# A change to a kernel

A Trainium2 kernel in raw Bass. Each change is traced through the code before it is run; then its result is given, and at the end why.

## The inputs

From the reference program:

~~~python
kernel_name = 'mk_conv_seq_d2_conv_nchw96_r4_8a7427'
~~~

The reference program's inputs, by name, type and shape:

~~~text
x: float32 [32, 24, 56, 56]
L0_conv_conv_w: float32 [24, 1, 7, 7]
L0_conv_conv_b: float32 [24]
L0_conv_ln_g: float32 [24]
L0_conv_ln_b: float32 [24]
L0_conv_w1: float32 [24, 96]
L0_conv_b1: float32 [96]
L0_conv_w2: float32 [96, 24]
L0_conv_b2: float32 [24]
L0_conv_layer_scale: float32 [24, 1, 1]
L1_conv_fc1_w: float32 [24, 24]
L1_conv_fc1_b: float32 [24]
L1_conv_fc1_s: float32 [24]
L1_conv_fc1_t: float32 [24]
L1_conv_ew: float32 [48, 48]
L1_conv_eb: float32 [48]
L1_conv_es: float32 [48]
L1_conv_et: float32 [48]
L1_conv_fc2_w: float32 [24, 48]
L1_conv_fc2_b: float32 [24]
L1_conv_fc2_s: float32 [24]
L1_conv_fc2_t: float32 [24]
~~~

## The kernel

This version passes the check below. Parts that the changes do not touch are left out, as marked.

~~~python
import concourse.bass as bass
import concourse.mybir as mybir
from contextlib import ExitStack
B, C, HW = 32, 24, 56
F = 4 * C
O = 2 * C
KS = 7
PAD = KS // 2
WS = 8
NN = WS * WS
NB = 8
IMG = HW * HW
CHAN = C * IMG
G = 4
Q = B // (2 * G)
SR = WS
L = SR * HW
NS = HW // SR
NI = Q * NS
NSTEP = 2 * NI
WX = HW // WS
NBLK = 4
LB = L // NBLK
NU = NI * WX
GR = 64 + O
W2 = HW // 2
NSH = (KS + 1) // 2
NCB = 4
ICH = B // 2
# ... lines 30 to 36 stand in the diff
                  ("keep", 1), ("one", 1),
                  ("w1", F), ("w2", 32), ("ls_row", 32), ("ln_g", 1), ("ln_b", 1), ("b1", 1), ("b2", 1), ("ls", 1),
                  ("conv_b", C),
                  ("fc1", 128), ("s1", 1), ("b1f", 1), ("t1", 1),
                  ("edge_p", G * O), ("edge_a", O), ("edge_b", O), ("edge_t", O), ("es_row", O),
                  ("fc2", 64), ("s2_row", 64), ("s2", 1), ("b2f", 1), ("t2", 1)):
# ... lines 43 to 45 left out
def build(nc, x, zfilt, params, out):
# ... lines 47 to 49 left out
    with ctx:
        def sb(name, shape, dt=F32):
            return ctx.enter_context(nc.sbuf_tensor(name, shape, dt))
        def sem(name):
            return ctx.enter_context(nc.semaphore(name))
        def at_least(eng, s, count):
            if isinstance(count, int) and count <= 0:
                return
            eng.wait_ge(s, count)
        conv_d = nc.dram_tensor("conv_d", (C, 2, HW, B, W2), F32, kind="Internal").ap()
        x1_d = nc.dram_tensor("x1_d", (NI, G, 2 * C, L), F32, kind="Internal").ap()
        idx_d = nc.dram_tensor("idx_d", (2 * WX, 128, G * NB), U16, kind="Internal").ap()
        par = sb("par", [128, NCOL])
        def P(name):
            a, n = COLS[name]
            return par[:, a:a + n]
# ... lines 66 to 74 left out
        sq = sb("sq", [128, L])
        hcs = sb("hcs", [128, NBUF, L])
# ... lines 77 to 80 left out
        hn = sb("hn", [128, 2, L])
        gl = flat[0:F, 0:2 * G * L].rearrange("p (k g l) -> p k g l", k=2, g=G)
        hr = flat[:, 2 * G * L:(2 * G + 2 * NH) * L].rearrange("p (a l) -> p a l", l=L)
# ... lines 84 to 89 left out
        wp = sb("wp", [128, 2, 2, O])
        wq = sb("wq", [128, O])
        ws = sb("ws", [128, O])
        f2 = sb("f2", [128, 64])
        c2 = sb("c2", [128, 1])
        identb = sb("identb", [128, 128], BF)
        nidentb = sb("nidentb", [128, 128], BF)
        negb = sb("negb", [128, 2, NN], BF)
# ... lines 98 to 104 stand in the diff
        sq2 = sb("sq2", [128, 2 * L])
        nv = sb("nv", [128, WX * G])
        hsq = sb("hsq", [128, WX * G])
# ... lines 108 to 111 left out
        idxb = sb("idxb", [128, 2, NN, G, NB], U16)
        onehot = sb("onehot", [128, 2, NN, G, NB], BF)
        pb = sb("pb", [128, 2, 3, G, O], BF)
        gel = sb("gel", [GR, 2, G, NN, NB])
        top = sb("top", [GR, 2, G, NN])
        og = sb("og", [GR, 2, G, WX, NN])
        bank = ctx.enter_context(nc.psum_tensor("bank", [128, 8, 512], F32))
        par_in, zeroed, mhalf_set = sem("par_in"), sem("zeroed"), sem("mhalf_set")
        ready, lnb_dot, edge_set = sem("ready"), sem("lnb_dot"), sem("edge_set")
        conv_in = [sem(f"conv_in{i}") for i in range(NCB)]
        conv_dup, conv_zeroed, toep_zeroed = sem("conv_dup"), sem("conv_zeroed"), sem("toep_zeroed")
        conv_mm = sem("conv_mm")
        conv_evac_a, conv_evac_v = sem("conv_evac_a"), sem("conv_evac_v")
        conv_out = [sem(f"conv_out{i}") for i in range(NCB)]
        h_in = [sem(f"h_in{i}") for i in range(NH)]
        x_in = [sem(f"x_in{i}") for i in range(2)]
        x1_out = [sem(f"x1_out{i}") for i in range(2)]
        ctr_d, var_d, mm1_d, mm2_d = sem("ctr_d"), sem("var_d"), sem("mm1_d"), sem("mm2_d")
        sq_d, gelu_d, ve_d, pow_d, hn_d, x1_dn = (sem("sq_d"), sem("gelu_d"), sem("ve_d"), sem("pow_d"), sem("hn_d"),
                                                  sem("x1_dn"))
        hcs_d, rse_d, rb_d = sem("hcs_d"), sem("rse_d"), sem("rb_d")
        s = {}
        for name in ("fc1_mm", "y_done", "ysq_done", "norm_mm", "nv_done", "rn_done", "hrn_done", "rne_done", "rn_mm", "rnt_done",
                     "xa_done", "xs_done", "dist_mm", "p_mm", "hi_done", "res1_mm", "mid_done", "res2_mm", "lo_done",
                     "t8_done", "idx_done", "onehot_done", "gat_mm", "self_mm", "selfg_done", "gel_done", "top_done",
                     "og_done", "fc2_mm", "fin_done"):
            s[name] = sem("g_" + name)
        x1t_in = [sem(f"x1t_in{i}") for i in range(2)]
        x1r_in = [sem(f"x1r_in{i}") for i in range(2)]
        final_out = [sem(f"final_out{i}") for i in range(2)]
        idx_out = sem("idx_out")
        idx_in = [sem(f"idx_in{i}") for i in range(2)]
# ... lines 144 to 150 stand in the diff
        block = ctx.enter_context(nc.Block())
        @block.sync
        def _(sp):
            def load_channel(c, b):
                sp.dma_start(xrow[b][0:HW, :, PAD:PAD + HW], x[:, c, :, :].rearrange("b h w -> h b w")
                             ).then_inc(conv_in[b], 16)
                for pi, po, s0, kx0 in ((0, 0, 0, 0), (1, 1, 0, 0), (1, 0, 0, 1), (0, 1, 1, 1)):
# ... lines 158 to 160 left out
                    sp.dma_start(toep[b][64 * pi:64 * pi + HW, s0:s0 + n, 64 * po:64 * po + HW], band
                                 ).then_inc(conv_in[b], 16)
            def store_channel(c, b):
                sp.wait_ge(conv_evac_a, c + 1)
                sp.wait_ge(conv_evac_v, c + 1)
                for p in range(2):
                    sp.dma_start(conv_d[c, p, :, :, :].rearrange("h b v -> h (b v)"), cvo[b][64 * p:64 * p + HW, :]
                                 ).then_inc(conv_out[b], 16)
            for b in range(NCB):
                sp.wait_ge(conv_zeroed, b + 1)
                sp.wait_ge(toep_zeroed, b + 1)
                load_channel(b, b)
                if b == 1:
                    sp.dma_start(par[:, :], params).then_inc(par_in, 16)
            with sp.Fori(0, C // NCB - 1) as j:
                for b in range(NCB):
                    sp.wait_ge(conv_mm, NCB * j + (b + 1))
# ... lines 178 to 181 left out
            for b in range(NCB):
                sp.wait_ge(conv_out[b], 32 * (C // NCB))
            sp.wait_ge(zeroed, 1)
# ... lines 185 to 199 left out
            def store_x1(i, b):
                sp.wait_ge(x1_dn, 2 * (i + 1))
# ... lines 202 to 218 left out
            def load_iter(i, b):
                at_least(sp, s["fc1_mm"], 2 * (i - 1))
                for g in range(G):
                    sp.dma_start(x1t[32 * g:32 * g + C, b, :, :],
                                 x1_d[i, g, :, :].rearrange("(u c) l -> c u l", u=2)).then_inc(x1t_in[b], 16)
            def load_res(i, b):
                at_least(sp, s["fin_done"], 2 * (i - 1))
                for p in range(2):
                    sp.dma_start(x1r[64 * p:64 * p + 2 * C, b, :, :], x1_d[i, p:G:2, :, :].rearrange("a c l -> c a l")
                                 ).then_inc(x1r_in[b], 16)
            def store_iter(i, b):
                q, st = i // NS, i % NS
                sp.wait_ge(s["fin_done"], 2 * (i + 1))
                for p in range(2):
                    for u in range(2):
                        dst = out[bass.ds(8 * q + (2 * p + u), 2, 4), :, bass.ts(st, SR), :]
                        sp.dma_start(dst.rearrange("a c h w -> c a (h w)"), outs[64 * p + C * u:64 * p + C * u + C, b, :, :]
                                     ).then_inc(final_out[b], 16)
            def pass_idx(m, r):
                k = r % 2
                sp.wait_ge(s["idx_done"], G * (m + 1))
                sp.dma_start(idx_d[r % (2 * WX), :, :], idx[:, k, :, :].rearrange("p s k -> p (s k)")
                             ).then_inc(idx_out, 16)
                sp.wait_ge(idx_out, 16 * (m + 1))
                for h in range(2):
                    half = idx_d[r % (2 * WX), NN * h:NN * h + NN, :]
                    spread = bass.AP(tensor=half.tensor, offset=half.offset, ap=[[0, NN], [1, NN * G * NB]])
                    sp.dma_start(idxb[NN * h:NN * h + NN, k, :, :, :].rearrange("p i s k -> p (i s k)"), spread
                                 ).then_inc(idx_in[k], 16)
            for b in range(2):
                sp.wait_ge(x1_out[b], 16 * G * (NI // 2 - 1))
                load_iter(b, b)
                store_x1(NI - 2 + b, b)
            for b in range(2):
# ... lines 253 to 278 stand in the diff
        @block.gpsimd
        def _(pool):
            for b in range(NCB):
# ... lines 282 to 285 left out
            for t in (ht, xt):
                last = nc.gpsimd.memset(t[:, :, :], 0.0)
            last.then_inc(zeroed, 1)
            pool.wait_ge(mhalf_set, 1)
            def inv_std(m):
                pool.wait_ge(ve_d, m + 1)
                at_least(pool, rse_d, m)
                nc.gpsimd.tensor_tensor(rs[:, :], ve[:, :], mhalf[0:LB, 0:NBLK * G], ALU.pow).then_inc(pow_d, 1)
            inv_std(0)
            with pool.Fori(1, NSTEP) as m:
                inv_std(m)
            def inv_norm(i):
# ... lines 298 to 325 stand in the diff
            def conv_leave(j, b):
                act.wait_ge(conv_mm, NCB * j + (b + 1))
                at_least(act, conv_out[b], 32 * j)
                nc.scalar.activation(cvo[b][:, 0:CL], bank[0:KC, 2 * b, 0:CL], ACT.Identity,
# ... lines 330 to 333 left out
            with act.Fori(1, C // NCB) as j:
                for b in range(NCB):
                    conv_leave(j, b)
            def square(m, r):
                act.wait_ge(ctr_d, m + 1)
                nc.scalar.activation(sq[:, :], bank[:, 0, 0:L], ACT.Square).then_inc(sq_d, 1)
                at_least(act, hn_d, m - NBUF + 1)
                nc.scalar.copy(hcs[:, r % NBUF, :], bank[:, 0, 0:L]).then_inc(hcs_d, 1)
            def gelu(m, r):
                at_least(act, mm2_d, m - 1)
                for g in range(G):
                    act.wait_ge(mm1_d, G * m + (g + 1))
                    nc.scalar.activation(gl[:, r % 2, g, :], bank[0:F, 3 + g, 0:L], ACT.Gelu, bias=b1s[:, 0:1],
# ... lines 347 to 352 left out
                square(m + 3, m + 3)
                gelu(m, m)
            with act.Fori(1, NSTEP // NBUF - 1) as j:
# ... lines 356 to 385 stand in the diff
                               ).then_inc(done, 1)
            def edge_gelu(n, k, t):
                act.wait_ge(s["gat_mm"], G * n + (t + 1))
                if t == 0:
                    at_least(act, s["top_done"], n - 1)
# ... lines 391 to 452 stand in the diff
                nc.vector.memset(toep[b][:, :, :], 0.0).then_inc(toep_zeroed, 1)
            nc.vector.memset(bank[:, 0:7, L:512], 0.0)
            def duplicate(j, b):
# ... lines 456 to 458 left out
            def conv_leave(j, b):
                dve.wait_ge(conv_mm, NCB * j + (b + 1))
                at_least(dve, conv_out[b], 32 * j)
                nc.vector.tensor_scalar(cvo[b][:, CL:2 * CL], bank[0:KC, 2 * b + 1, 0:CL],
# ... lines 463 to 490 left out
            nc.vector.tensor_tensor(ws[:, :], P("edge_a"), P("es_row"), ALU.mult).then_inc(edge_set, 1)
            dve.wait_ge(edge_set, 1)
            nc.vector.tensor_tensor(wq[:, :], wq[:, :], P("es_row"), ALU.mult)
            nc.vector.tensor_tensor(ws[:, :], ws[:, :], P("edge_t"), ALU.add).then_inc(edge_set, 1)
            dve.wait_ge(edge_set, 2)
            nc.vector.tensor_tensor(wq[:, :], wq[:, :], P("edge_t"), ALU.add)
            nc.vector.tensor_tensor(f2[:, :], P("fc2"), P("s2_row"), ALU.mult)
# ... lines 498 to 500 left out
            nc.vector.tensor_copy(negb[:, :, :], P("negi").unsqueeze(1).broadcast_to([128, 2, NN])).then_inc(ready, 1)
            dve.wait_ge(ready, 1)
            dve.wait_ge(zeroed, 1)
            def add_eps(m):
                dve.wait_ge(var_d, m + 1)
                at_least(dve, pow_d, m)
                nc.vector.tensor_scalar(ve[:, :], bank[0:LB, 2, 0:NBLK * G], 1e-5, None, ALU.add).then_inc(ve_d, 1)
# ... lines 508 to 518 left out
            def residual(m, r, old):
                dve.wait_ge(mm2_d, m + 1)
                dve.wait_ge(x_in[r % NBUF // 2], 16 * G * (old + 1))
                at_least(dve, x1_out[r % NBUF // 2], 16 * G * old)
                nc.vector.scalar_tensor_tensor(x1o[:, r % NBUF, :], bank[:, 7, 0:L], b2s[:, 0:1],
                                               xt[:, r % NBUF, :], ALU.add, ALU.add).then_inc(x1_dn, 1)
            def mlp_slot(m, r, old, first=False):
                end = NSTEP if isinstance(m, int) else 1 << 30
                now = m if isinstance(m, int) else 0
                if now + 1 < end:
                    normalise(m + 1, r + 1)
                if not first:
                    residual(m - 1, (r - 1) % NBUF, old)
# ... lines 532 to 541 left out
            for m in range(NBUF):
                mlp_slot(m, m, 0, first=m == 0)
            mlp_slot(NBUF, 0, 0)
# ... lines 545 to 551 stand in the diff
                nc.vector.tensor_scalar(hsq[:, :], bank[:, bk, 0:WX * G], -0.5, None, ALU.mult).then_inc(s["nv_done"], 1)
            def spread_norm(i):
                dve.wait_ge(s["rn_done"], i + 1)
                at_least(dve, s["rn_mm"], 2 * i)
                nc.vector.tensor_tensor(hsq[:, :], hsq[:, :], rn[:, :], ALU.mult).then_inc(s["hrn_done"], 1)
                nc.vector.tensor_copy(rne[:, :, :, 0:C].rearrange("p w g c -> p (w g) c"),
                                      rn[:, :].unsqueeze(2).broadcast_to([128, WX * G, C]))
                dve.wait_ge(s["hrn_done"], i + 1)
# ... lines 560 to 566 stand in the diff
            def find8(m, k):
                for t in range(G):
                    nc.vector.max_index(idx[:, k, t, :], t8[:, k, t, :], dist_of(t)).then_inc(s["idx_done"], 1)
            def make_onehot(m, k, half):
                dve.wait_ge(idx_in[k], 32 * (half + 1))
                nc.vector.tensor_scalar(onehot[:, k, :, :, :].rearrange("p i s k -> p (i s k)"),
                                        idxb[:, k, :, :, :].rearrange("p i s k -> p (i s k)"), P("row_j"), None,
                                        ALU.is_equal).then_inc(s["onehot_done"], 1)
            def reduce(n, k):
                dve.wait_ge(s["gel_done"], G * (n + 1))
                nc.vector.tensor_reduce(top[:, k, :, :], gel[:, k, :, :, :], axis=mybir.AxisListType.X, op=ALU.max
                                        ).then_inc(s["top_done"], 1)
            def with_self(n, k, i, wx, b):
                dve.wait_ge(s["top_done"], n + 1)
                if wx == 0:
                    dve.wait_ge(s["selfg_done"], G * (i + 1))
                here = og[:, b, :, wx, :]
                nc.vector.tensor_tensor(here, here, top[:, k, :, :], ALU.max).then_inc(s["og_done"], 1)
            def final(i, b, old, a):
                dve.wait_ge(s["fc2_mm"], 2 * (2 * i + (a + 1)))
# ... lines 587 to 619 stand in the diff
                if m == NSTEP - 2:
                    norms(0, EARLY[0])
# ... lines 622 to 641 stand in the diff
            def conv_channel(j, b):
                pe.wait_ge(conv_dup, NCB * j + (b + 1))
                at_least(pe, conv_evac_a, NCB * j + (b - NCB + 1))
                at_least(pe, conv_evac_v, NCB * j + (b - NCB + 1))
                for sh in range(NSH):
                    for ch in range(2):
                        last = mm(bank[0:KC, 2 * b + ch, 0:CL].rearrange("p (b v) -> p b v", v=W2), toep[b][:, sh, :],
                                  xrow[b][0:KC, ICH * ch:ICH * (ch + 1), 2 * sh:2 * sh + HW - 1:2],
                                  start=sh == 0, stop=sh == NSH - 1)
                last.then_inc(conv_mm, 1)
            for b in range(NCB):
                conv_channel(0, b)
            with pe.Fori(1, C // NCB) as j:
# ... lines 655 to 659 left out
            mm(bank[0:F, 6, 0:1], P("w1")[0:C, :], P("ln_b")[0:C, :], start=True, stop=True).then_inc(lnb_dot, 1)
            pe.wait_ge(ready, 1)
            pe.wait_ge(zeroed, 1)
            def centre(m, r, old):
                b = r // 2 % NH
                pe.wait_ge(h_in[b], 16 * G * (old + 1))
# ... lines 666 to 670 left out
            def variance(m):
                pe.wait_ge(sq_d, m + 1)
                at_least(pe, ve_d, m)
                for k in range(NBLK):
                    last = mm(bank[0:LB, 2, G * k:G * k + G], sq[:, LB * k:LB * k + LB], P("mean4"), start=True, stop=True)
                last.then_inc(var_d, 1)
            def turn_std(m, r):
                pe.wait_ge(rse_d, m + 1)
                at_least(pe, hn_d, m)
                for k in range(NBLK):
                    last = mm(bank[:, 1, LB * k:LB * k + LB], rse[:, r % 2, k, :, :].rearrange("p g c -> p (g c)"),
                              P("ident")[0:LB, 0:LB], start=True, stop=True)
                last.then_inc(rb_d, 1)
# ... lines 684 to 689 left out
            def contract(m, r):
                at_least(pe, x1_dn, m)
                pe.wait_ge(gelu_d, G * (m + 1))
                for g in range(G):
                    last = mm(bank[32 * g:32 * g + 32, 7, 0:L], w2s[:, :], gl[:, r % 2, g, :], start=True, stop=True)
                last.then_inc(mm2_d, 1)
            def mlp_slot(m, r, j, first=False):
                end = NSTEP if isinstance(m, int) else 1 << 30
                now = m if isinstance(m, int) else 0
# ... lines 699 to 712 left out
            for m in range(2 * NH):
                mlp_slot(m, m, 0, first=m == 0)
# ... lines 715 to 764 stand in the diff
                    pe.wait_ge(s["xs_done"], 2 * i + 1)
                if wx == 4:
# ... lines 767 to 785 stand in the diff
                                  wp[:, r, :, :].rearrange("p a o -> p (a o)"), start=u == 0, stop=False,
                                  skip_group_check=True)
                last.then_inc(s["p_mm"], 1)
            def subtract(n, k, part, waits, done):
                pe.wait_ge(waits, n + 1)
                mm(bank[:, 3, 0:G * O], nidentb[:, :], pb[:, k, part, :, :].rearrange("p g o -> p (g o)"),
                   start=False, stop=part == 1, skip_group_check=True).then_inc(done, 1)
            def node(n, b, wx):
                at_least(pe, s["gel_done"], G * n)
                for u in range(2):
                    for g in range(G):
# ... lines 797 to 879 stand in the diff
    from concourse import mybir as mb
    from concourse.bass_utils import run_bass_kernel_spmd
    a = {k: np.asarray(v) for k, v in inputs.items()}
    par = np.zeros((128, NCOL), np.float32)
    def P(name):
        at, n = COLS[name]
        return par[:, at:at + n]
    for g in range(G):
# ... lines 888 to 890 left out
        P("norm4")[r, g] = 1.0
    P("ident")[:] = np.eye(128)
    for u in range(2):
        r = slice(NN * u, NN * u + NN)
        P("negi")[r] = NEG * np.eye(NN)
        P("row_j")[r, 0] = np.arange(NN)
    w1, w2 = a["L0_conv_w1"], a["L0_conv_w2"]
    fc1, ew, fc2 = a["L1_conv_fc1_w"], a["L1_conv_ew"], a["L1_conv_fc2_w"]
# ... lines 899 to 935 left out
~~~

## The check

Each version is built for the chip and then run in the instruction-level simulator with its race detector on. The run must end, and the outputs must be finite and agree with the reference within bounds. A version can fail by a data race, a semaphore race, a deadlock, NaN or inf, wrong values, a read of memory that it has not written, or a refusal by the build. The simulator fills memory that was never written with NaN and refuses most reads of bytes that still belong to an earlier tile.

## Change 1, to the kernel above

~~~diff
--- before.py
+++ after.py
@@ -30,7 +30,7 @@
 KC = 64 + HW
 ZL = 2 * HW - 1
 NEG = -16384.0
-TAKEN = 2.0 ** 100
+NY = 3
 COLS = {}
 _at = 0
 for _name, _n in (("center", 128), ("mean4", G), ("norm4", G), ("ident", 128), ("negi", NN), ("row_j", 1),
@@ -98,7 +98,7 @@
         x1t = ht[:, :, :].rearrange("p (b u) l -> p b u l", b=2)
         x1r = xt[:, :, :].rearrange("p (b u) l -> p b u l", b=2)
         outs = x1o[:, :, :].rearrange("p (b u) l -> p b u l", b=2)
-        yb = sb("yb", [128, 2, WX, 2, NN])
+        yb = sb("yb", [128, NY, WX, 2, NN])
         xa = sb("xa", [128, 2, WX, 2, NN])
         rnt = sb("rnt", [128, WX, 2, NN])
         xs = sb("xs", [128, 2, WX, 2, NN])
@@ -144,7 +144,8 @@
         CL = ICH * W2
         EARLY = (0, 2)
         EB = (0, 1, 5, 6)
-        DB = (2, 4)
+        DB = 2
+        MA, MB = 7, 4
         ORDER = (0, 3, 2, 1)
         def window(r, a):
             return 2 * a if r == 0 else 3 - 2 * a
@@ -253,26 +254,21 @@
                 load_res(b, b)
             for b in range(2):
                 sp.wait_ge(x1_out[b], 16 * G * (NI // 2))
-            def sp_slot(n, i, r, more=True, store=True, last=False, ahead3=True):
-                wx, b = r % WX, r // WX
-                if more and wx == 0:
-                    load_iter(i + 2, b)
-                if store and wx == 3:
-                    store_iter(i - 1, 1 - b)
-                if store and not last and wx == 3:
-                    load_res(i + 1, 1 - b)
-                if ahead3:
-                    pass_idx(n + 3, r + 3)
+            def sp_slot(n):
+                i, wx = divmod(n, WX)
+                if wx == 0 and i + 3 < NI:
+                    load_iter(i + 3, (i + 3) % 2)
+                if wx == 3 and i >= 1:
+                    store_iter(i - 1, (i - 1) % 2)
+                    if i + 1 < NI:
+                        load_res(i + 1, (i + 1) % 2)
+                if n + 3 < NU:
+                    pass_idx(n + 3, (n + 3) % (2 * WX))
+            load_iter(2, 0)
             for n in range(3):
                 pass_idx(n, n)
-            for r in range(2 * WX):
-                sp_slot(r, r // WX, r, store=r >= WX)
-            with sp.Fori(1, NI // 2 - 1) as j:
-                for r in range(2 * WX):
-                    sp_slot(2 * WX * j + r, 2 * j + r // WX, r)
-            for r in range(2 * WX):
-                n = NU - 2 * WX + r
-                sp_slot(n, NI - 2 + r // WX, r, more=False, last=r >= WX, ahead3=n + 3 < NU)
+            for n in range(NU):
+                sp_slot(n)
             store_iter(NI - 1, 1)
             for b in range(2):
                 sp.wait_ge(final_out[b], 64 * (NI // 2))
@@ -298,28 +294,18 @@
                 pool.wait_ge(s["nv_done"], i + 1)
                 at_least(pool, s["rne_done"], i)
                 nc.gpsimd.tensor_tensor(rn[:, :], nv[:, :], mhalf[:, :], ALU.pow).then_inc(s["rn_done"], 1)
-            def scale_y(i, b, k):
+            def scale_y(i, k):
                 lo, hi = ((0, 4), (4, WX))[k]
                 pool.wait_ge(s["rnt_done"], 2 * i + (k + 1))
+                b, y = i % 2, i % NY
                 nc.gpsimd.tensor_tensor(xa[:, b, lo:hi, :, :].rearrange("p w u i -> p (w u i)"),
                                         rnt[:, lo:hi, :, :].rearrange("p w u i -> p (w u i)"),
-                                        yb[:, b, lo:hi, :, :].rearrange("p w u i -> p (w u i)"), ALU.mult
+                                        yb[:, y, lo:hi, :, :].rearrange("p w u i -> p (w u i)"), ALU.mult
                                         ).then_inc(s["xa_done"], 1)
-            def pool_slot(n, i, r, pre=True):
-                wx, b = r % WX, r // WX
-                if pre and wx == 1:
-                    inv_norm(i + 1)
-                if pre and wx == 2:
-                    scale_y(i + 1, (b + 1) % 2, 0)
-                    scale_y(i + 1, (b + 1) % 2, 1)
-            inv_norm(0)
-            for k in range(2):
-                scale_y(0, 0, k)
-            with pool.Fori(0, NI // 2 - 1) as j:
-                for r in range(2 * WX):
-                    pool_slot(2 * WX * j + r, 2 * j + r // WX, r)
-            for n in range(NU - 2 * WX, NU):
-                pool_slot(n, n // WX, n % (2 * WX), pre=n // WX + 1 < NI)
+            for i in range(NI):
+                inv_norm(i)
+                for k in range(2):
+                    scale_y(i, k)
         @block.scalar
         def _(act):
             act.wait_ge(par_in, 16)
@@ -356,30 +342,31 @@
                 for r in range(NBUF):
                     square(NBUF * j + (r + 3), r + 3)
                     gelu(NBUF * j + r, r)
-            def make_y(i, b, u, banks=(7, 7)):
+            def make_y(i, u, where):
                 act.wait_ge(s["fc1_mm"], 2 * i + (u + 1))
-                nc.scalar.activation(yb[:, b, :, u, :], bank[:, banks[u], 0:L].rearrange("p (w i) -> p w i", w=WX),
+                nc.scalar.activation(yb[:, i % NY, :, u, :], bank[:, where, 0:L].rearrange("p (w i) -> p w i", w=WX),
                                      ACT.Identity, bias=c1[:, 0:1],
                                      scale=P("s1")).then_inc(s["y_done"], 1)
-            def square_y(i, b):
+            def square_y(i):
                 act.wait_ge(s["y_done"], 2 * (i + 1))
-                nc.scalar.activation(sq2[:, :], yb[:, b, :, :, :].rearrange("p w u i -> p (w u i)"), ACT.Square
+                nc.scalar.activation(sq2[:, :], yb[:, i % NY, :, :, :].rearrange("p w u i -> p (w u i)"), ACT.Square
                                      ).then_inc(s["ysq_done"], 1)
-            def take_norm(i, k, banks=(7, 7)):
+            def take_norm(i, k, where):
                 lo, hi = ((0, 4), (4, WX))[k]
                 act.wait_ge(s["rn_mm"], 2 * i + (k + 1))
                 nc.scalar.copy(rnt[:, lo:hi, :, :].rearrange("p w u i -> p (w u i)"),
-                               bank[:, banks[k], 0:(hi - lo) * 2 * NN]).then_inc(s["rnt_done"], 1)
-            def stationary(i, b, k):
+                               bank[:, where, 0:(hi - lo) * 2 * NN]).then_inc(s["rnt_done"], 1)
+            def stationary(i, k):
                 lo, hi = ((0, 4), (4, WX))[k]
+                b = i % 2
                 act.wait_ge(s["xa_done"], 2 * i + (k + 1))
                 nc.scalar.activation(xs[:, b, lo:hi, :, :].rearrange("p w u i -> p (w u i)"),
                                      xa[:, b, lo:hi, :, :].rearrange("p w u i -> p (w u i)"), ACT.Identity,
                                      bias=P("one"), scale=P("keep")).then_inc(s["xs_done"], 1)
-            def self_gelu(i, b, x):
+            def self_gelu(i, x):
                 act.wait_ge(s["self_mm"], G * i + (x + 1))
-                nc.scalar.activation(og[:, b, x, :, :].rearrange("p w i -> p (w i)"), bank[0:GR, 7, 0:L], ACT.Gelu
-                                     ).then_inc(s["selfg_done"], 1)
+                nc.scalar.activation(og[:, i % 2, x, :, :].rearrange("p w i -> p (w i)"),
+                                     bank[0:GR, MB if x == 0 else MA, 0:L], ACT.Gelu).then_inc(s["selfg_done"], 1)
             def split(n, k, part, waits, done):
                 act.wait_ge(waits, n + 1)
                 nc.scalar.copy(pb[:, k, part, :, :].rearrange("p g o -> p (g o)"), bank[:, 3, 0:G * O]
@@ -391,62 +378,58 @@
                 x = ORDER[t]
                 nc.scalar.activation(gel[:, k, x, :, :].rearrange("p i k -> p (i k)"), bank[0:GR, EB[x], :], ACT.Gelu
                                      ).then_inc(s["gel_done"], 1)
-            def act_slot(n, i, j, r, gather=True, ahead1=True, pre=True, early=True):
-                wx, b, k = r % WX, r // WX, r % 2
-                bn = (b + 1) % 2
+            def act_slot(n):
+                i, wx = divmod(n, WX)
+                k = n % 2
+                gather, ahead1 = n >= 0, -1 <= n < NU - 1
                 if ahead1:
                     split(n + 1, 1 - k, 0, s["p_mm"], s["hi_done"])
-                if pre and wx == 0:
-                    make_y(i + 1, bn, 1)
-                    square_y(i + 1, bn)
-                if pre and wx == 3:
-                    take_norm(i + 1, 1)
-                if pre and wx == 4:
-                    self_gelu(i + 1, bn, 0)
-                if pre and wx == 5:
-                    self_gelu(i + 1, bn, 2)
                 if gather:
                     edge_gelu(n, k, 0)
                     edge_gelu(n, k, 1)
-                    edge_gelu(n, k, 2)
                 if ahead1:
                     split(n + 1, 1 - k, 1, s["res1_mm"], s["mid_done"])
                 if gather:
+                    edge_gelu(n, k, 2)
                     edge_gelu(n, k, 3)
                 if ahead1:
                     split(n + 1, 1 - k, 2, s["res2_mm"], s["lo_done"])
-                if pre and wx == 2:
-                    take_norm(i + 1, 0)
-                if pre and wx == 3:
-                    stationary(i + 1, bn, 0)
-                if pre and wx == 4:
-                    self_gelu(i + 1, bn, 1)
-                    stationary(i + 1, bn, 1)
-                if pre and wx == 5:
-                    self_gelu(i + 1, bn, 3)
-                if early and wx == 6:
-                    make_y(i + 2, b, 0)
+                if wx == 0:
+                    self_gelu(i, 3)
+                    if i + 2 < NI:
+                        make_y(i + 2, 0, MB)
+                if wx == 3 and i + 2 < NI:
+                    make_y(i + 2, 1, MA)
+                if wx == 4 and i + 2 < NI:
+                    square_y(i + 2)
+                if i + 1 < NI:
+                    if wx == 1:
+                        take_norm(i + 1, 0, MA)
+                    if wx == 2:
+                        take_norm(i + 1, 1, MA)
+                        stationary(i + 1, 0)
+                    if wx == 4:
+                        self_gelu(i + 1, 0)
+                    if wx == 5:
+                        self_gelu(i + 1, 1)
+                        stationary(i + 1, 1)
+                    if wx == 6:
+                        self_gelu(i + 1, 2)
             for m in range(NSTEP - NBUF, NSTEP):
                 if m + 3 < NSTEP:
                     square(m + 3, m + 3)
                 gelu(m, m)
                 if m == NSTEP - 3:
                     for u in range(2):
-                        make_y(0, 0, u, banks=EARLY)
-                    square_y(0, 0)
+                        make_y(0, u, EARLY[u])
+                    square_y(0)
             for k in range(2):
-                take_norm(0, k, banks=EARLY)
-            stationary(0, 0, 0)
-            for n in (-3, -2, -1):
-                act_slot(n, -1, -1, n + 2 * WX, gather=False, ahead1=n == -1)
-            for n in range(2 * WX):
-                act_slot(n, n // WX, 0, n)
-            with act.Fori(1, NI // 2 - 1) as j:
-                for r in range(2 * WX):
-                    act_slot(2 * WX * j + r, 2 * j + r // WX, j, r)
-            for n in range(NU - 2 * WX, NU):
-                i = n // WX
-                act_slot(n, i, NI // 2 - 1, n % (2 * WX), ahead1=n + 1 < NU, pre=i + 1 < NI, early=False)
+                take_norm(0, k, EARLY[k])
+            stationary(0, 0)
+            make_y(1, 0, MB)
+            make_y(1, 1, MA)
+            for n in range(-3, NU):
+                act_slot(n)
         @block.vector
         def _(dve):
             for b in range(NCB):
@@ -545,7 +528,7 @@
             with dve.Fori(1, NSTEP // NBUF - 1) as j:
                 for r in range(1, NBUF + 1):
                     mlp_slot(NBUF * j + r, r, j)
-            def norms(i, bk=7):
+            def norms(i, bk=MB):
                 dve.wait_ge(s["norm_mm"], i + 1)
                 at_least(dve, s["rn_done"], i)
                 nc.vector.tensor_scalar(nv[:, :], bank[:, bk, 0:WX * G], 1e-24, None, ALU.max)
@@ -560,7 +543,7 @@
                 nc.vector.tensor_tensor(rne[:, :, :, C].rearrange("p w g -> p (w g)"), hsq[:, :], rn[:, :], ALU.mult
                                         ).then_inc(s["rne_done"], 1)
             def dist_of(t):
-                return bank[:, DB[t % 2], NN * (t // 2):NN * (t // 2) + NN]
+                return bank[:, DB, NN * t:NN * t + NN]
             def top8(m, k):
                 for t in range(G):
                     nc.vector.max(t8[:, k, t, :], dist_of(t)).then_inc(s["t8_done"], 1)
@@ -587,33 +570,29 @@
                 if a == 0:
                     dve.wait_ge(x1r_in[b], 32 * (old + 1))
                     at_least(dve, final_out[b], 64 * old)
-                nc.vector.scalar_tensor_tensor(outs[:, b, a, :], bank[:, 7, 0:L], c2[:, 0:1], x1r[:, b, a, :],
+                nc.vector.scalar_tensor_tensor(outs[:, b, a, :], bank[:, MB, 0:L], c2[:, 0:1], x1r[:, b, a, :],
                                                ALU.add, ALU.add).then_inc(s["fin_done"], 1)
-            def dve_slot(n, i, j, r, tree=True, ahead1=True, ahead3=True, pre=True, post=True):
-                wx, b, k = r % WX, r // WX, r % 2
-                bn = (b + 1) % 2
-                if pre and wx == 1:
-                    norms(i + 1)
-                if pre and wx == 2:
+            def dve_slot(n):
+                i, wx = divmod(n, WX)
+                k = n % 2
+                if n >= 1:
+                    reduce(n - 1, 1 - k)
+                if wx == 6 and i + 2 < NI:
+                    norms(i + 2)
+                if wx == 2 and i >= 1:
+                    final(i - 1, (i - 1) % 2, (i - 1) // 2, 0)
+                if wx == 3 and i >= 1:
+                    final(i - 1, (i - 1) % 2, (i - 1) // 2, 1)
+                if -1 <= n < NU - 1:
+                    make_onehot(n + 1, 1 - k, (n + 1) // 2)
+                if n >= 1:
+                    with_self(n - 1, 1 - k, (n - 1) // WX, (n - 1) % WX, (n - 1) // WX % 2)
+                if wx == 0 and i + 1 < NI:
                     spread_norm(i + 1)
-                if post and wx == 2:
-                    final(i - 1, bn, j - bn, 1)
-                wt, bt = (wx - 1) % WX, ((r - 1) % (2 * WX)) // WX
-                it = i + (wx - 1) // WX
-                if tree:
-                    reduce(n - 1, 1 - k)
-                if post and wx == 1:
-                    final(i - 1, bn, j - bn, 0)
-                if ahead3:
+                if n + 3 < NU:
                     dve.wait_ge(s["dist_mm"], n + 4)
-                if tree:
-                    with_self(n - 1, 1 - k, it, wt, bt)
-                if ahead3:
                     top8(n + 3, 1 - k)
                     dve.wait_ge(s["t8_done"], G * (n + 4))
-                if ahead1:
-                    make_onehot(n + 1, 1 - k, WX * j + (r + 1) // 2)
-                if ahead3:
                     find8(n + 3, 1 - k)
             for m in range(NSTEP - NBUF + 1, NSTEP):
                 mlp_slot(m, m % NBUF, (m - 1) // NBUF)
@@ -622,20 +601,15 @@
             spread_norm(0)
             residual(NSTEP - 1, NBUF - 1, NSTEP // NBUF - 1)
             for n in (-3, -2, -1):
-                dve_slot(n, -1, -1, n + 2 * WX, tree=False, ahead1=n == -1, pre=False, post=False)
+                dve_slot(n)
             for b in range(2):
                 dve.wait_ge(x1_out[b], 16 * G * (NI // 2))
-            for n in range(2 * WX):
-                dve_slot(n, n // WX, 0, n, tree=n > 0, post=n >= WX)
-            with dve.Fori(1, NI // 2 - 1) as j:
-                for r in range(2 * WX):
-                    dve_slot(2 * WX * j + r, 2 * j + r // WX, j, r)
-            for n in range(NU - 2 * WX, NU):
-                i = n // WX
-                dve_slot(n, i, NI // 2 - 1, n % (2 * WX), ahead1=n + 1 < NU, ahead3=n + 3 < NU, pre=i + 1 < NI)
-            dve_slot(NU, NI, NI // 2, 0, ahead1=False, ahead3=False, pre=False, post=False)
+            for n in range(NU):
+                dve_slot(n)
+            reduce(NU - 1, (NU - 1) % 2)
+            with_self(NU - 1, (NU - 1) % 2, NI - 1, WX - 1, (NI - 1) % 2)
             for a in range(2):
-                final(NI - 1, 1, NI // 2 - 1, a)
+                final(NI - 1, (NI - 1) % 2, (NI - 1) // 2, a)
         @block.tensor
         def _(pe):
             mm = nc.tensor.matmul
@@ -715,50 +689,57 @@
             with pe.Fori(1, NSTEP // (2 * NH) - 1) as j:
                 for r in range(2 * NH):
                     mlp_slot(2 * NH * j + r, r, j)
-            def fc1(i, b, old, u, banks=(7, 7)):
+            def fc1(i, u, where):
                 if u == 0:
-                    pe.wait_ge(x1t_in[b], 64 * (old + 1))
-                    at_least(pe, s["selfg_done"], G * i)
-                elif banks[0] == banks[1]:
-                    pe.wait_ge(s["y_done"], 2 * i + 1)
-                mm(bank[:, banks[u], 0:L].rearrange("p (w r c) -> p w r c", w=WX, c=WS), P("fc1"),
-                   x1t[:, b, u, :].rearrange("p (r w c) -> p w r c", w=WX, c=WS), start=True, stop=True
+                    pe.wait_ge(x1t_in[i % 2], 64 * (i // 2 + 1))
+                    at_least(pe, s["nv_done"], i)
+                else:
+                    at_least(pe, s["rnt_done"], 2 * i)
+                mm(bank[:, where, 0:L].rearrange("p (w r c) -> p w r c", w=WX, c=WS), P("fc1"),
+                   x1t[:, i % 2, u, :].rearrange("p (r w c) -> p w r c", w=WX, c=WS), start=True, stop=True
                    ).then_inc(s["fc1_mm"], 1)
-            def norm(i, bk=7):
+            def norm(i, where):
                 pe.wait_ge(s["ysq_done"], i + 1)
+                at_least(pe, s["selfg_done"], G * (i - 1) + 1)
                 for w in range(WX):
-                    last = mm(bank[:, bk, G * w:G * w + G], sq2[:, 128 * w:128 * w + 128], P("norm4"), start=True, stop=True)
+                    last = mm(bank[:, where, G * w:G * w + G], sq2[:, 128 * w:128 * w + 128], P("norm4"), start=True,
+                              stop=True)
                 last.then_inc(s["norm_mm"], 1)
-            def turn_norm(i, k, bk=7):
+            def turn_norm(i, k, where):
                 if k == 0:
                     pe.wait_ge(s["rne_done"], i + 1)
-                    at_least(pe, s["fin_done"], 2 * (i - 1))
-                elif bk == 7:
+                    at_least(pe, s["selfg_done"], G * i)
+                elif where == MA:
                     pe.wait_ge(s["rnt_done"], 2 * i + 1)
                 lo, hi = ((0, 4), (4, WX))[k]
                 for w in range(lo, hi):
-                    last = mm(bank[:, bk, 128 * (w - lo):128 * (w - lo) + 128],
+                    last = mm(bank[:, where, 128 * (w - lo):128 * (w - lo) + 128],
                               rne[:, w, :, :].rearrange("p g c -> p (g c)"), P("ident"), start=True, stop=True)
                 last.then_inc(s["rn_mm"], 1)
-            def self_term(i, b, x):
+            def self_term(i, x):
                 if x == 0:
+                    pe.wait_ge(s["y_done"], min(2 * (i + 1) + 1, 2 * NI))
+                    at_least(pe, s["fin_done"], 2 * (i - 1))
+                elif x == 1:
+                    pe.wait_ge(s["y_done"], min(2 * (i + 2), 2 * NI))
                     pe.wait_ge(s["rnt_done"], 2 * (i + 1))
-                at_least(pe, s["selfg_done"], G * i + x)
+                else:
+                    pe.wait_ge(s["selfg_done"], G * i + x)
                 for u in range(2):
-                    last = mm(bank[64 * u:64 * u + O, 7, 0:L], ws[32 * x:32 * x + C + 1, :],
-                              yb[32 * x:32 * x + C + 1, b, :, u, :], start=True, stop=True)
+                    last = mm(bank[64 * u:64 * u + O, MB if x == 0 else MA, 0:L], ws[32 * x:32 * x + C + 1, :],
+                              yb[32 * x:32 * x + C + 1, i % NY, :, u, :], start=True, stop=True)
                 last.then_inc(s["self_mm"], 1)
-            def fc2(i, b, a, last_turn):
+            def fc2(i, a):
                 if a == 0:
                     pe.wait_ge(s["og_done"], WX * (i + 1))
-                    pe.wait_ge(s["selfg_done"], G * (min(i + 2, NI) if isinstance(i, int) else i + 2))
-                    if not last_turn:
-                        pe.wait_ge(s["nv_done"], i + 3)
+                    pe.wait_ge(s["y_done"], min(2 * (i + 3) + 1, 2 * NI))
+                    pe.wait_ge(s["nv_done"], min(i + 3, NI))
+                    pe.wait_ge(s["selfg_done"], G * min(i + 2, NI))
                 else:
                     pe.wait_ge(s["fin_done"], 2 * i + 1)
                 for p in range(2):
-                    mm(bank[64 * p:64 * p + 64, 7, 0:L], f2[0:GR, :],
-                       og[:, b, 2 * a + p, :, :].rearrange("p w (r c) -> p r w c", c=WS), start=True, stop=True
+                    mm(bank[64 * p:64 * p + 64, MB, 0:L], f2[0:GR, :],
+                       og[:, i % 2, 2 * a + p, :, :].rearrange("p w (r c) -> p r w c", c=WS), start=True, stop=True
                        ).then_inc(s["fc2_mm"], 1)
             def dist(m, i, b, wx):
                 if wx == 0:
@@ -767,19 +748,19 @@
                     pe.wait_ge(s["xs_done"], 2 * i + 2)
                 at_least(pe, s["idx_done"], G * m)
                 for a in range(2):
-                    mm(bank[:, DB[a], 0:2 * NN], identb[:, :], negb[:, :, :].rearrange("p u i -> p (u i)"), start=True,
-                       stop=False, skip_group_check=True)
-                for u in range(2):
-                    for a in range(2):
+                    mm(bank[:, DB, 2 * NN * a:2 * NN * a + 2 * NN], identb[:, :], negb[:, :, :].rearrange("p u i -> p (u i)"),
+                       start=a == 0, stop=False, skip_group_check=True)
+                    for u in range(2):
                         for r in range(2):
                             g = window(r, a)
-                            last = mm(bank[64 * r:64 * r + NN, DB[a], u * NN:(u + 1) * NN],
+                            last = mm(bank[64 * r:64 * r + NN, DB, (2 * a + u) * NN:(2 * a + u + 1) * NN],
                                       xs[32 * g:32 * g + C + 1, b, wx, u, :], xa[32 * g:32 * g + C + 1, b, wx, u, :],
                                       start=False, stop=True, skip_group_check=True)
                 last.then_inc(s["dist_mm"], 1)
             def project(m, i, b, wx):
                 if wx == 0:
                     pe.wait_ge(s["y_done"], 2 * (i + 1))
+                at_least(pe, s["lo_done"], m)
                 for u in range(2):
                     for r in range(2):
                         last = mm(bank[64 * r:64 * r + NN, 3, 2 * O * u:2 * O * u + 2 * O], yb[:, b, wx, u, :],
@@ -797,83 +778,80 @@
                         mm(bank[64 * u:64 * u + O, EB[g], :], wq[32 * g:32 * g + C + 1, :],
                            yb[32 * g:32 * g + C + 1, b, wx, u, :].unsqueeze(2).broadcast_to([C + 1, NN, NB]),
                            start=True, stop=False, skip_group_check=True)
-            def gather(n, k):
-                for a in range(2):
-                    for part in range(3):
-                        for r in range(2):
-                            for u in range(2):
-                                last = mm(bank[64 * u:64 * u + O, EB[window(r, a)], :],
-                                          pb[64 * r:64 * r + NN, k, part, 2 * u + a, :],
-                                          onehot[64 * r:64 * r + NN, k, :, 2 * u + a, :], start=False, stop=part == 2,
-                                          skip_group_check=True)
-                            if part == 2:
-                                last.then_inc(s["gat_mm"], 1)
-            def pe_slot(n, i, j, r, gath=True, ahead1=True, ahead3=True, pre=True, post=True, early=True):
-                wx, b, k = r % WX, r // WX, r % 2
-                r1, r3 = (r + 1) % (2 * WX), (r + 3) % (2 * WX)
-                bn = (b + 1) % 2
-                if gath:
-                    node(n, b, wx)
+            def gather(n, k, a):
+                if a == 0:
                     pe.wait_ge(s["lo_done"], n + 1)
                     pe.wait_ge(s["onehot_done"], n + 1)
+                for part in range(3):
+                    for r in range(2):
+                        for u in range(2):
+                            last = mm(bank[64 * u:64 * u + O, EB[window(r, a)], :],
+                                      pb[64 * r:64 * r + NN, k, part, 2 * u + a, :],
+                                      onehot[64 * r:64 * r + NN, k, :, 2 * u + a, :], start=False, stop=part == 2,
+                                      skip_group_check=True)
+                        if part == 2:
+                            last.then_inc(s["gat_mm"], 1)
+            def pe_slot(n):
+                i, wx = divmod(n, WX)
+                k = n % 2
+                i1, wx1 = divmod(n + 1, WX)
+                i3, wx3 = divmod(n + 3, WX)
+                gath, ahead1, ahead3 = n >= 0, -1 <= n < NU - 1, n + 3 < NU
+                if gath:
+                    node(n, i % NY, wx)
                 if ahead1:
-                    project(n + 1, i + (wx + 1) // WX, r1 // WX, r1 % WX)
+                    project(n + 1, i1, i1 % NY, wx1)
                 if gath:
-                    gather(n, k)
+                    gather(n, k, 0)
                 if ahead1:
                     subtract(n + 1, 1 - k, 0, s["hi_done"], s["res1_mm"])
-                if post and wx == 1:
-                    fc2(i - 1, bn, 0, not pre)
-                if pre and wx == 2:
-                    turn_norm(i + 1, 0)
-                if pre and wx == 4:
-                    self_term(i + 1, bn, 1)
-                if pre and wx == 5:
-                    self_term(i + 1, bn, 3)
-                if early and wx == 6:
-                    fc1(i + 2, b, j + 1, 0)
+                if gath:
+                    gather(n, k, 1)
+                if wx == 0:
+                    self_term(i, 3)
+                if wx == 1 and i + 1 < NI:
+                    turn_norm(i + 1, 0, MA)
+                if wx == 2 and i + 1 < NI:
+                    turn_norm(i + 1, 1, MA)
+                if wx == 5 and i + 1 < NI:
+                    self_term(i + 1, 1)
                 if ahead3:
-                    dist(n + 3, i + (wx + 3) // WX, r3 // WX, r3 % WX)
+                    dist(n + 3, i3, i3 % 2, wx3)
                 if ahead1:
                     subtract(n + 1, 1 - k, 1, s["mid_done"], s["res2_mm"])
-                if pre and wx == 0:
-                    norm(i + 1)
-                if post and wx == 1:
-                    fc2(i - 1, bn, 1, not pre)
-                if pre and wx == 2:
-                    turn_norm(i + 1, 1)
-                if pre and wx == 3:
-                    self_term(i + 1, bn, 0)
-                if pre and wx == 4:
-                    self_term(i + 1, bn, 2)
-                if early and wx == 6:
-                    fc1(i + 2, b, j + 1, 1)
+                if wx == 0 and i + 2 < NI:
+                    fc1(i + 2, 0, MB)
+                if wx == 1 and i >= 1:
+                    fc2(i - 1, 0)
+                if wx == 2 and i >= 1:
+                    fc2(i - 1, 1)
+                if wx == 3 and i + 2 < NI:
+                    fc1(i + 2, 1, MA)
+                if wx == 4 and i + 1 < NI:
+                    self_term(i + 1, 0)
+                if wx == 5 and i + 2 < NI:
+                    norm(i + 2, MB)
+                if wx == 6 and i + 1 < NI:
+                    self_term(i + 1, 2)
             for m in range(NSTEP - 2 * NH, NSTEP):
                 mlp_slot(m, m % (2 * NH), m // (2 * NH))
                 if m == NSTEP - 3:
                     pe.wait_ge(hcs_d, NSTEP)
                     pe.wait_ge(ve_d, NSTEP)
                     for u in range(2):
-                        fc1(0, 0, 0, u, banks=EARLY)
+                        fc1(0, u, EARLY[u])
                 if m == NSTEP - 2:
                     norm(0, EARLY[0])
             contract(NSTEP - 1, NSTEP - 1)
             for k in range(2):
                 turn_norm(0, k, EARLY[k])
+            fc1(1, 0, MB)
             pe.wait_ge(x1_dn, NSTEP)
-            self_term(0, 0, 0)
-            for n in (-3, -2, -1):
-                pe_slot(n, -1, -1, n + 2 * WX, gath=False, ahead1=n == -1, post=False)
-            for r in range(2 * WX):
-                pe_slot(r, r // WX, 0, r, post=r >= WX)
-            with pe.Fori(1, NI // 2 - 1) as j:
-                for r in range(2 * WX):
-                    pe_slot(2 * WX * j + r, 2 * j + r // WX, j, r)
-            for r in range(2 * WX):
-                n = NU - 2 * WX + r
-                pe_slot(n, NI - 2 + r // WX, NI // 2 - 1, r, ahead1=n + 1 < NU, ahead3=n + 3 < NU, pre=r < WX, early=False)
+            fc1(1, 1, MA)
+            for n in range(-3, NU):
+                pe_slot(n)
             for a in range(2):
-                fc2(NI - 1, 1, a, True)
+                fc2(NI - 1, a)
 def kernel(**inputs):
     import numpy as np
     import concourse.bacc as bacc
~~~

### Trace

1. Hunks in order.
 - TAKEN is replaced by NY = 3.
 - yb goes from 2 to 3 slots.
 - DB becomes the single bank 2, and MA, MB = 7, 4 are new.
 - sp loops are unrolled and load_iter runs three ahead.
 - pool loops are unrolled, and scale_y reads yb[i % NY].
 - act: make_y, take_norm, self_gelu on MA/MB, new slot order.
 - dve: norms and final on MB; dist_of reads bank 2 at NN*t; new order.
 - pe: fc1, norm, turn_norm, self_term and fc2 get banks and waits; dist is packed into one bank; project waits lo_done; gather is split by a.

2. Space. yb gains 7\*2\*64\*4 = 3584 bytes per partition. The total cannot be formed because allocations are left out, and the growth is small.

3. SP. Is x1t free at load_iter(2,0)? It waits fc1_mm >= 2, which is both fc1(0) matmuls. At slot 0, load_iter(3,1) waits 4, which is fc1(1), issued before the slots. At slot 7i, load_iter(i+3) waits 2(i+2); fc1(i+1,1) stands in pe slot 7(i-1)+3. x1t_in rises by 64 per load, and fc1 waits 64*(i//2+1), so loads of one parity never share a wait. store_iter(i-1) in slot 7i+3 waits fin_done >= 2i, given by dve slots 7i+2 and 7i+3 ahead of their dist wait. No cycle.

4. Start-up on bank 4. contract(55) waited for every gelu, so fc1(1,0,MB) overwrites nothing live. fc1(1,1,MA) follows x1_dn >= 56 and rnt_done >= 2. The latter also shows bank 2 was read before dist(0). In slot -3 (divmod gives i=-1, wx=4), self_term(0,0) waits y_done >= 3, so make_y(1,0) has left bank 4. norm(1,MB) in slot -2 waits ysq_done >= 2 and selfg_done >= 1; act slot -3 supplies both. norms(1) is in dve slot -1. This closes.

5. Bank 4 in a middle turn i:
 - fc1(i+2,0) at wx 0 waits nv_done >= i+2, given by norms(i+1) at the previous wx 6.
 - fc2(i-1,0) at wx 1 waits y_done >= 2(i+2)+1, supplied by act at wx 0.
 - fc2(i-1,1) waits fin_done 2i-1, supplied by dve slot wx 2.
 - self_term(i+1,0) at wx 4 waits fin_done >= 2i.
 - norm(i+2) at wx 5 waits selfg_done >= 4(i+1)+1.
 
 Each reader is counted before the next writer. At the end, fc2(27,0) waits og_done 196, y_done min(61,56)=56, nv_done 28 and selfg_done 112, all reached.

6. Bank 7: self terms 1, 2, 3; then turn_norm(i+1,0) after selfg_done >= 4(i+1); k=1 after rnt_done 2(i+1)+1; fc1(i+2,1) after rnt_done 2(i+2); self_term(i+1,1) after y_done 2(i+3). self_term(i,3) in slot 7i needs selfg 4i+3, from act at wx 6. Ordered.

7. yb with three slots. make_y(i+2,0) writes slot (i+2)%3 = (i-1)%3. The last reader of turn i-1 is node in slot 7i-1, and make_y waits for fc1 issued later on pe; matmuls complete in order per the Trainium skill's TensorE page. pool's scale_y(i-1) was awaited by stationary. node and project are passed i % NY and i1 % NY. sq2 is rewritten at wx 4 after act took rn_mm, which follows the earlier norm.

8. DVE order. make_onehot(n+1) writes the onehot slot that gather(n-1) read; reduce(n-1) ahead of it waited gel_done G*n. find8(n+3) still follows make_onehot(n+1), so pass_idx(n+3) cannot overwrite idxb early. The count (n+1)//2 gives 0, 0, 1, 1, as needed. spread_norm(i+1) at wx 0 waits rn_done i+2, which pool gives after nv_done i+2.

9. Act against pe inside a slot. act does split 0, gelu 0, gelu 1, split 1, gelu 2, gelu 3, split 2. pe does project, gather a=0 (two gat_mm), subtract 0, gather a=1, subtract 1. Every wait has its increment earlier on the other queue. project(m) waits lo_done m before it restarts bank 3.

10. dist flags. Does the second negb matmul, with `start=a == 0` false, add onto stale data? The a=0 matmul covers 128 partitions and, per the Trainium skill's PSUM page, clears the bits of the whole 2 KiB bank. Columns 128:256 are therefore overwritten, then added to. dist(m) waits idx_done G*m, so no dve read of bank 2 overlaps. The flags are right.

11. dist column order. The old write was at `DB[a], u * NN`, and the old read `DB[t % 2], NN * (t // 2)`, so t = 2u+a. The new write is at `(2 * a + u) * NN` and the new read at `NN * t`, so t = 2a+u. Do the consumers follow?
 - find8 stores idx[:, k, t, :].
 - pass_idx carries "p s k" unchanged into idxb slot s = t, and make_onehot keeps s.
 - gather reads `onehot[..., 2 * u + a, :]` beside `pb[..., 2 * u + a, :]`.
 - project writes columns 2\*O\*u with "p a o", so pb slot 2u+a really is (u, a).

12. By hand. For u=0, a=1, gather takes slot 1 of onehot. Slot 1 came from columns 64:128, written with a=0, u=1. For u=1, a=0 it takes slot 2, which holds a=1, u=0. Slots 0 and 3 agree. Half of all windows therefore gather their own projections with the neighbour indices of another image. The indices are valid 0..63 values, so everything stays finite and written. This happens in all 196 units, on every schedule. No printed line swaps the slots back.

13. Weighing. Waits, banks and buffer lifetimes held in the traced turns, and no cycle was found. The certain fault is the slot order 2a+u against 2u+a, which changes the maximum over neighbours in half the windows. The forecast is that the run ends with finite outputs that disagree with the reference. What could soften this is only a small scale of the edge branch beside the residual, set in lines not printed.

Verdict before the run: it gives wrong values (chance of passing: 4 in 100).

### Result

The version failed with a data race.

~~~text
PsumBankConflict: PSUM bank conflict (core 0): PE WRITE(bank) and the earlier PE WRITE(bank) both use PSUM bank 2, partitions 0-31, and nothing orders them: the earlier instruction is PE instruction #1167 and engine PE is only synchronized with PE instructions through #1161. PSUM collision: two Tensor Engine matmuls from different row tiles (stationary operands at SBUF partitions 0 and 64, tiling mode 32x64) write the same PSUM bank quadrant (partitions 0-63 and 0-63) without ordering. The PE array runs different row tiles of one tiling mode concurrently; on trn2 this is NRT error 1004 (PSUM_COLLISION) at 4 or more fp32 columns per matmul and silently wrong sums at 1-2 columns.
Prior Instruction I-11089 :  PE Matmult out=[dt.float32@bank_set+1088:[[4096, 64], [1, 64]]] in=[dt.float32@xa_set+64:[[1792, 25], [1, 64]], dt.float32@xs_set+64:[[1792, 25], [1, 64]]] start_tensor_calc=False stop_tensor_calc=True tile_size=(32, 64) tile_position=(0, 0) 
Current Instruction I-11092 :  PE Matmult out=[dt.float32@bank_set+1152:[[4096, 64], [1, 64]]] in=[dt.float32@xa_set+114688:[[1792, 25], [1, 64]], dt.float32@xs_set+114688:[[1792, 25], [1, 64]]] start_tensor_calc=False stop_tensor_calc=True tile_size=(32, 64) tile_position=(64, 0) 
~~~

## Trying a fix

The message names two PE writes in bank 2, partitions 0-63. The prior one, at +1088, is column 64 (a=0, u=1) from SBUF partition 0 (g=0). The current one, at +1152, is column 128 (a=1, u=0) from partition 64 (g=2). `window(r, a)` gives each half two row tiles: 0 and 2, 3 and 1. `DB = (2, 4)` kept them in separate banks; `DB = 2` joins them, and the negb matmul between orders nothing. A repair must complete a=0 before a=1 starts. Bank 4 is now MB, so a semaphore raised by the last a=0 matmul does it. The later self terms in MA already wait for `selfg_done`. Steps 11 and 12 found a second fault, the slot order; `dist_of` alone can restore t = 2u+a.

~~~diff
--- before.py
+++ after.py
@@ -134,5 +134,5 @@
         for name in ("fc1_mm", "y_done", "ysq_done", "norm_mm", "nv_done", "rn_done", "hrn_done", "rne_done", "rn_mm", "rnt_done",
                      "xa_done", "xs_done", "dist_mm", "p_mm", "hi_done", "res1_mm", "mid_done", "res2_mm", "lo_done",
-                     "t8_done", "idx_done", "onehot_done", "gat_mm", "self_mm", "selfg_done", "gel_done", "top_done",
+                        "t8_done", "idx_done", "onehot_done", "gat_mm", "self_mm", "selfg_done", "gel_done", "top_done", "dist_half",
                      "og_done", "fc2_mm", "fin_done"):
             s[name] = sem("g_" + name)
@@ -544,5 +544,6 @@
                                         ).then_inc(s["rne_done"], 1)
             def dist_of(t):
-                return bank[:, DB, NN * t:NN * t + NN]
+                at = NN * (2 * (t % 2) + t // 2)
+                return bank[:, DB, at:at + NN]
             def top8(m, k):
                 for t in range(G):
@@ -757,4 +758,7 @@
                                       xs[32 * g:32 * g + C + 1, b, wx, u, :], xa[32 * g:32 * g + C + 1, b, wx, u, :],
                                       start=False, stop=True, skip_group_check=True)
+                    if a == 0:
+                        last.then_inc(s["dist_half"], 1)
+                        pe.wait_ge(s["dist_half"], m + 1)
                 last.then_inc(s["dist_mm"], 1)
             def project(m, i, b, wx):
~~~

The wait counts one a=0 group per unit, already issued on the same queue, so it cannot deadlock, and matmuls complete in order. `idx_done` orders a=1 before the next unit. The read at 2a+u makes t = 2u+a again, as gather expects. One semaphore is added. The rest of the new schedule has not yet run past the first `dist`, so a hidden race there is the main risk; the waits recounted from the code all close. Chance of passing: 83 in 100.

The patched version passed the check.

The pass confirms that the wait on `dist_half` removes the conflict and that the new schedule runs through; it was not run on a chip. It cures the fault by letting the a=1 half of `dist` start only after the a=0 half has completed. Three hunks ran together, so the `dist_of` line is not proven alone. "orders nothing" is too strong: the message shows only that the checker does not count the negb matmul.

## Why change 1 failed

The deciding rule is in the message and the Trainium skill's PSUM page: different row tiles of one tiling mode must not write one bank quadrant unordered. Before the change, `DB = (2, 4)` gave each bank quadrant a single row tile, so `dist` needed no wait inside it.

On a chip, the skill page measures error 1004 at 4 or more columns, and these have 64. Here a full-array `negb` matmul stands between the named pair. The checker does not count it as ordering, and whether it separates the pair on a chip was not run. Harm is therefore unclear.

The trace in hindsight. Step 10 is right about the flags but incomplete. It examined `start=a == 0`, the cleared bits and the dve reads, then said "The flags are right", without asking which PE row tiles write bank 2. Step 13 is false where it said that the banks "held" and where it forecast that the run ends. Evaluating `window(0, a)` for both values of `a` beside `xs[32 * g:...]` and `64 * r` would have shown the conflict.

Steps 11 and 12 found a second, genuine fault in the slot order. The patched version mends it: `dist_of` reads from `NN * (2 * (t % 2) + t // 2)`. Its wrong values were not run, because the conflict stopped the run first. Step 13 ranked the faults without the earlier one.

To carry over. When matmul outputs from separate PSUM banks are packed into one, list each matmul's stationary start partition (its row tile) against its bank and output quadrant. Writes from different row tiles of one tiling mode need separate banks or quadrants, or a wait or an explicit drain between them that shows the first has completed, since PE issue order does not suffice.
